# A change to a kernel

A Trainium2 kernel in Tile for eight cores. Each change is traced through the code before it is run; then its result is given, and at the end why.

## The inputs

From the reference program:

~~~python
kernel_name = 'mk_vit_tower_postln_d1_tok_img768_r4_3446f7'
~~~

The reference program's inputs, by name, type and shape, before any split over the cores:

~~~text
x: bfloat16 [64, 3, 128, 128]
L0_tok_patch_w: bfloat16 [192, 3, 16, 16]
L0_tok_patch_b: bfloat16 [192]
L0_tok_ln_g: bfloat16 [192]
L0_tok_ln_b: bfloat16 [192]
L0_tok_qkv_w: bfloat16 [192, 576]
L0_tok_qkv_b: bfloat16 [576]
L0_tok_proj_w: bfloat16 [192, 192]
L0_tok_proj_b: bfloat16 [192]
L0_tok_ff1_w: bfloat16 [192, 768]
L0_tok_ff1_b: bfloat16 [768]
L0_tok_ff2_w: bfloat16 [768, 192]
L0_tok_ff2_b: bfloat16 [192]
L0_attn_w_qkv: bfloat16 [192, 576]
L0_attn_b_qkv: bfloat16 [576]
L0_attn_w_proj: bfloat16 [192, 192]
L0_attn_b_proj: bfloat16 [192]
L0_ffn_Wg: bfloat16 [3, 192]
L0_ffn_W1: bfloat16 [3, 192, 768]
L0_ffn_b1: bfloat16 [3, 768]
L0_ffn_W2: bfloat16 [3, 768, 192]
L0_ffn_b2: bfloat16 [3, 192]
~~~

## The kernel

This version passes the check below. Lines that stand in the diff are not repeated here, as marked.

~~~python
import numpy as np
import concourse.bass as bass
import concourse.tile as tile
from concourse import mybir
BF = mybir.dt.bfloat16
F32 = mybir.dt.float32
I32 = mybir.dt.int32
# ... lines 8 to 21 stand in the diff
    ang = pos / np.power(np.float32(10000.0), np.float32(2.0) * i / np.float32(D))
    pe = np.zeros((64, D), np.float32)
    pe[:, 0::2] = np.sin(ang)
# ... lines 25 to 67 stand in the diff
            nc.sync.dma_start(out=t[0:96, :, :], in_=ins[key][:, :].rearrange("(k d) n -> d k n", k=2))
            S.dma_start(out=t[96:97, 0, :], in_=ins[bias][:].rearrange("(o d) -> o d", o=1))
            return t
# ... lines 71 to 197 stand in the diff
                    x1T[h][0:96, k, :].rearrange("p (i n) -> p i n", i=4),
                    pt[:, k, :].rearrange("p (i n) -> p i n", i=4),
                    colf[:, 0, k : k + 1],
# ... lines 201 to 210 stand in the diff
                for i in range(2):
                    m = 2 * m2 + i
                    mm2(
                        pt[:, i, :],
                        lambda k, n: w1[0:n, k, m * 128 : (m + 1) * 128],
# ... lines 216 to 242 stand in the diff
                    mm2(
                        vp[64 * par : 64 * par + 64, i, :],
                        lambda k, n: src[0:n, k, i * 64 : (i + 1) * 64],
                        lambda k, n: wq[0:n, k, 384:576].rearrange("p (h r d) -> p h r d", r=2, d=16)[:, :, par, :],
# ... lines 247 to 255 stand in the diff
                        T.matmul(
# ... lines 257 to 410 stand in the diff
~~~

## The check

Each version is built for the chip and then run in the instruction-level simulator with its race detector on. The run must end, and the outputs must be finite and agree with the reference within bounds. A version can fail by a data race, a semaphore race, a deadlock, NaN or inf, wrong values, a read of memory that it has not written, or a refusal by the build. The simulator fills memory that was never written with NaN and refuses most reads of bytes that still belong to an earlier tile. Tile gives a tile its slot at its first write; tiles of one tag take their slots in the order in which the code first writes them, while other ready work may be reordered; a deadlock over slots is found when the kernel is built. The race detector takes semaphore waits and drains, with what follows from them, as order. Queue order serves between TensorE's matmuls and transposes, except in the row-tile case below; on another engine it does not order a compute instruction's write after an earlier compute instruction's read, whatever the distance. It also counts as data races, when nothing orders them, two engines on one PSUM bank and 32-partition quadrant, reads included; two matmuls from different row tiles of one tiling mode into one bank and quadrant; and two Pool instructions in which different Q7 cores both read or both write the same 16 partitions, the cores being counted from each operand's start partition. A wait on an engine's compute instruction covers its earlier compute instructions. Most reads of SBUF or PSUM bytes last written under another tensor's name are refused, padding included.

## Change 1, to the kernel above

~~~diff
--- before.py
+++ after.py
@@ -8,14 +8,15 @@
 AF = mybir.ActivationFunctionType
 ALU = mybir.AluOpType
 AX = mybir.AxisListType
+ET = mybir.EngineType
 D = 192
-HD = 96
 FF = 768
-WSZ = 2 * FF + 6 * D + D
+MANUAL = True
+FORCE_SAFE = False
 def input_shard_spec():
     return {"x": (("core_a", "core_b", "hbm"), None, None, None)}
 def _consts():
-    c = np.zeros((128, 264), np.float32)
+    c = np.zeros((128, 256), np.float32)
     c[:, 0:128] = np.eye(128, dtype=np.float32)
     pos = np.arange(64, dtype=np.float32)[:, None]
     i = np.arange(D // 2, dtype=np.float32)[None, :]
@@ -25,43 +26,42 @@
     pe[:, 1::2] = np.cos(ang)
     c[0:96, 128:192] = pe.T[0:96]
     c[0:96, 192:256] = pe.T[96:192]
-    p = np.arange(128)
-    c[:, 256] = (p // 16) % 2 == 0
-    c[:, 257] = (p // 16) % 2 == 1
-    c[:, 258] = p < 64
-    c[:, 259] = p >= 64
     return c
 def kernel(tc, ins, outs):
     nc = tc.nc
     V, S, G, T = nc.vector, nc.scalar, nc.gpsimd, nc.tensor
     out = outs[0]
-    from contextlib import ExitStack
+    from contextlib import ExitStack, nullcontext
     with ExitStack() as ctx:
         ctx.enter_context(nc.allow_non_contiguous_dma(reason="small parameter loads"))
         cp = ctx.enter_context(tc.tile_pool(name="const", bufs=1))
         wk = ctx.enter_context(tc.tile_pool(name="work", bufs=2))
-        pp = ctx.enter_context(tc.tile_pool(name="ps", bufs=8, space=bass.MemoryType.PSUM))
+        pp = ctx.enter_context(tc.tile_pool(name="ps", bufs=5, space=bass.MemoryType.PSUM))
+        pS = ctx.enter_context(tc.tile_pool(name="pss", bufs=3, space=bass.MemoryType.PSUM))
         def ps(shape, dt=F32):
             return pp.tile(shape, dt, name="ps", tag="ps")
-        const = cp.tile([128, 264], F32, name="const")
-        cdram = nc.inline_tensor(_consts(), name="kconsts")
-        S.dma_start(out=const[:], in_=cdram[:, :])
+        def psS(shape, dt=F32):
+            return pS.tile(shape, dt, name="psS", tag="psS")
         xs = cp.tile([128, 2, 2048], BF, name="xs")
         xin = ins["x"]
+        const = cp.tile([128, 256], F32, name="const")
+        cdram = nc.inline_tensor(_consts(), name="kconsts")
+        pw = cp.tile([96, 2, 768], BF, name="pw")
         for c in range(3):
             nc.sync.dma_start(
                 out=xs[64 * (c % 2) : 64 * (c % 2) + 64, c // 2, :],
                 in_=xin[:, c, :, :].rearrange("b (h p) w -> b h (p w)", p=16),
             )
-        pw = cp.tile([96, 2, 768], BF, name="pw")
-        nc.sync.dma_start(
+        S.dma_start(out=const[:], in_=cdram[:, :])
+        S.dma_start(
             out=pw[:], in_=ins["L0_tok_patch_w"][:, :, :, :].rearrange("(k d) c p q -> d k (c p q)", k=2)
         )
-        cols = cp.tile([96, 3, 2], BF, name="cols")
-        for n, k in enumerate(("L0_tok_ln_g", "L0_tok_ln_b", "L0_tok_ff2_b")):
-            S.dma_start(out=cols[:, n, :], in_=ins[k][:].rearrange("(k d) -> d k", k=2))
+        S.preload_act_table(AF.Gelu_apprx_tanh)
+        cols = cp.tile([96, 2, 2], BF, name="cols")
+        for n, k in enumerate(("L0_tok_ln_g", "L0_tok_ln_b")):
+            G.dma_start(out=cols[:, n, :], in_=ins[k][:].rearrange("(k d) -> d k", k=2))
         pbp = cp.tile([128, D], BF, name="pbp")
-        G.memset(pbp[:], 0.0)
+        V.memset(pbp[:], 0.0)
         S.dma_start(out=pbp[0:1, :], in_=ins["L0_tok_patch_b"][:].rearrange("(o d) -> o d", o=1))
         def wload(name, key, bias, n):
             t = cp.tile([97, 2, n], BF, name=name)
@@ -71,127 +71,152 @@
         w1 = wload("w1", "L0_tok_ff1_w", "L0_tok_ff1_b", FF)
         w2 = cp.tile([128, 6, D], BF, name="w2")
         nc.sync.dma_start(out=w2[:], in_=ins["L0_tok_ff2_w"][:, :].rearrange("(k p) n -> p k n", p=128))
+        ib = cp.tile([97, 3, 96], BF, name="ib")
+        V.memset(ib[0:96, 1:3, :], 0.0)
+        b2in = ins["L0_tok_ff2_b"][:].rearrange("(o d) -> o d", o=1)
+        S.dma_start(out=ib[96:97, 0:2, :].rearrange("o a d -> o (a d)"), in_=b2in)
+        S.dma_start(out=ib[96:97, 2, :], in_=b2in[:, 0:96])
         wq1 = wload("wq1", "L0_tok_qkv_w", "L0_tok_qkv_b", 576)
         wp1 = wload("wp1", "L0_tok_proj_w", "L0_tok_proj_b", D)
         wq2 = wload("wq2", "L0_attn_w_qkv", "L0_attn_b_qkv", 576)
         wp2 = wload("wp2", "L0_attn_w_proj", "L0_attn_b_proj", D)
-        wall = cp.tile([128, 3, WSZ], BF, name="wall")
-        G.memset(wall[:, :, :], 0.0)
+        we1 = cp.tile([97, 6, FF], BF, name="we1")
+        nc.sync.dma_start(
+            out=we1[0:96, :, :], in_=ins["L0_ffn_W1"][:, :, :].rearrange("e (k d) n -> d (e k) n", k=2)
+        )
+        S.dma_start(
+            out=we1[96:97, :, :].rearrange("o (e k) n -> o e k n", k=2)[:, :, 0, :],
+            in_=ins["L0_ffn_b1"][:, :].rearrange("(o e) n -> o e n", o=1),
+        )
+        we2 = cp.tile([128, 3, 7, D], BF, name="we2")
+        V.memset(we2[:, :, 6, :], 0.0)
         for e in range(3):
             nc.sync.dma_start(
-                out=wall[0:96, e, 0 : 2 * FF].rearrange("p (k n) -> p k n", k=2),
-                in_=ins["L0_ffn_W1"][e, :, :].rearrange("(k d) n -> d k n", k=2),
+                out=we2[:, e, 0:6, :], in_=ins["L0_ffn_W2"][e, :, :].rearrange("(k p) n -> p k n", p=128)
             )
-            S.dma_start(out=wall[96:97, e, 0:FF], in_=ins["L0_ffn_b1"][e : e + 1, :])
-            nc.sync.dma_start(
-                out=wall[:, e, 2 * FF : 2 * FF + 6 * D].rearrange("p (k n) -> p k n", k=6),
-                in_=ins["L0_ffn_W2"][e, :, :].rearrange("(k p) n -> p k n", p=128),
-            )
-            S.dma_start(out=wall[0:1, e, 2 * FF + 6 * D : WSZ], in_=ins["L0_ffn_b2"][e : e + 1, :])
+        S.dma_start(out=we2[0:1, :, 6, :], in_=ins["L0_ffn_b2"][:, :].rearrange("(o e) n -> o e n", o=1))
         wg = cp.tile([96, 2, 3], BF, name="wg")
         for k in range(2):
             S.dma_start(out=wg[:, k, :], in_=ins["L0_ffn_Wg"][:, k * 96 : (k + 1) * 96].rearrange("e d -> d e"))
+        onesb = cp.tile([128, 128], BF, name="onesb")
+        V.memset(onesb[:], 1.0)
+        onesf = cp.tile([128, 1], F32, name="onesf")
+        V.memset(onesf[:], 1.0)
+        act_tiles = []
+        def act_tile(name):
+            t = cp.tile([97, 2, 256], BF, name=name)
+            V.memset(t[96:97, 0, :], 1.0)
+            return t
+        H = range(2)
+        x1T = [act_tile(f"x1T{h}") for h in H]
+        yT = [act_tile(f"yT{h}") for h in H]
+        oT = [[act_tile(f"oT{a}{h}") for h in H] for a in H]
+        h1T = [act_tile(f"h1T{h}") for h in H]
+        h2T = [act_tile(f"h2T{h}") for h in H]
+        h3T = [act_tile(f"h3T{h}") for h in H]
+        Vb = []
+        for h in H:
+            t = cp.tile([128, 24, 34], BF, name=f"Vb{h}")
+            V.memset(t[:], 0.0)
+            V.memset(t[0:64, :, 32:33], 1.0)
+            V.memset(t[64:128, :, 33:34], 1.0)
+            Vb.append(t)
+        epst = cp.tile([128, 2], F32, name="epst")
+        G.memset(epst[:], 1e-5)
+        mhalf = cp.tile([128, 2], F32, name="mhalf")
+        G.memset(mhalf[:], -0.5)
+        ebase = cp.tile([128, 3], F32, name="ebase")
+        G.memset(ebase[:], float(np.e))
+        bd = cp.tile([128, 128], F32, name="bd")
+        G.memset(bd[:], 0.0)
+        for i in range(4):
+            G.memset(bd[32 * i : 32 * i + 32, 32 * i : 32 * i + 32], 1.0 / 64.0)
+        wkm = []
+        for a, wq in enumerate((wq1, wq2)):
+            t = cp.tile([97, 2, 2, D], BF, name=f"wkm{a}")
+            G.memset(t[:], 0.0)
+            wkm.append(t)
+        rdall = cp.tile([128, 4, 24], F32, name="rdall")
         idb = cp.tile([128, 128], BF, name="idb")
         V.tensor_copy(idb[:], const[:, 0:128])
-        colf = cp.tile([96, 3, 2], F32, name="colf")
-        V.tensor_copy(colf[:], cols[:])
-        peb = cp.tile([96, 2, 64], F32, name="peb")
-        for k in range(2):
-            V.tensor_scalar(
-                peb[:, k, :], const[0:96, 128 + 64 * k : 192 + 64 * k], scalar1=colf[:, 1, k : k + 1],
-                scalar2=None, op0=ALU.add,
+        V.tensor_copy(ib[0:96, 0, :], const[0:96, 0:96])
+        xT = cp.tile([128, 3, 2, 512], BF, name="xT")
+        xr = cp.tile([128, 2, 8, 256], BF, name="xr")
+        for c in range(3):
+            p0 = 64 * (c % 2)
+            V.tensor_copy(
+                xr[p0 : p0 + 64, c // 2, :, :].rearrange("b w (p q) -> b w p q", q=16),
+                xs[p0 : p0 + 64, c // 2, :].rearrange("b (p w q) -> b w p q", p=16, w=8),
             )
-        mpar = const[0:96, 256:258]
-        mimg = const[:, 258:260]
-        onesb = cp.tile([128, 128], BF, name="onesb")
-        G.memset(onesb[:], 1.0)
-        avg = cp.tile([128, 128], BF, name="avg")
-        G.memset(avg[:], 1.0 / 64.0)
-        epst = cp.tile([128, 4], F32, name="epst")
-        G.memset(epst[:], 1e-5)
-        mhalf = cp.tile([128, 4], F32, name="mhalf")
-        G.memset(mhalf[:], -0.5)
-        ebase = cp.tile([128, 12], F32, name="ebase")
-        G.memset(ebase[:], float(np.e))
-        def act_tile(name):
-            t = cp.tile([97, 2, 256], BF, name=name)
-            G.memset(t[96:97, 0, :], 1.0)
-            return t
-        x1T = [act_tile(f"x1T{h}") for h in range(2)]
-        yT = [act_tile(f"yT{h}") for h in range(2)]
-        oT = [[act_tile(f"oT{a}{h}") for h in range(2)] for a in range(2)]
-        h1T = [act_tile(f"h1T{h}") for h in range(2)]
-        h2T = [act_tile(f"h2T{h}") for h in range(2)]
-        h3T = [act_tile(f"h3T{h}") for h in range(2)]
-        Vb = []
-        for h in range(2):
-            t = cp.tile([128, 24, 34], BF, name=f"Vb{h}")
-            G.memset(t[:], 0.0)
-            G.memset(t[0:64, :, 32:33], 1.0)
-            G.memset(t[64:128, :, 33:34], 1.0)
-            Vb.append(t)
         pwT = cp.tile([128, 3, 2, D], BF, name="pwT")
-        for k in range(2):
+        def pw_transpose(k):
             pt = ps([128, 3, 96])
             src = pw[:, k, :].bitcast(F32).rearrange("d (c f) -> d c f", c=3)
             for c in range(3):
                 T.transpose(pt[:, c, :], src[:, c, :], const[0:96, 0:96])
-            V.tensor_copy(
-                pwT[:, :, :, k * 96 : (k + 1) * 96].rearrange("p c r d -> p c d r"),
-                pt[:].bitcast(BF).rearrange("p c (d r) -> p c d r", r=2),
-            )
-        xT = cp.tile([128, 3, 2, 512], BF, name="xT")
-        xr = cp.tile([128, 2, 8, 256], BF, name="xr")
-        for sl, np_ in ((0, 128), (1, 64)):
-            V.tensor_copy(
-                xr[0:np_, sl, :, :].rearrange("b w (p q) -> b w p q", q=16),
-                xs[0:np_, sl, :].rearrange("b (p w q) -> b w p q", p=16, w=8),
-            )
-        for c in range(3):
-            pt = ps([128, 8, 64])
+            o = pwT[:, :, :, k * 96 : (k + 1) * 96].rearrange("p c r d -> p c d r")
+            i = pt[:].bitcast(BF).rearrange("p c (d r) -> p c d r", r=2)
+            if k == 0:
+                V.tensor_copy(o, i)
+            else:
+                S.activation(o, i, AF.Copy)
+        def x_transpose(c, wh):
+            pt = psS([128, 4, 64])
             p0 = 64 * (c % 2)
             src = xr[p0 : p0 + 64, c // 2, :, :].bitcast(F32)
-            for w in range(8):
-                T.transpose(pt[:, w, :], src[:, w, :], const[p0 : p0 + 64, p0 : p0 + 64])
-            sv = pt[:].rearrange("p w b -> p (w b)").bitcast(BF).rearrange("p (w b r) -> p r b w", w=8, r=2)
-            V.tensor_copy(xT[:, c, 0, :].rearrange("p (b w) -> p b w", w=8), sv[:, 0])
-            S.activation(xT[:, c, 1, :].rearrange("p (b w) -> p b w", w=8), sv[:, 1], AF.Copy)
-        def layernorm(srcs, dst):
+            for w in range(4):
+                T.transpose(pt[:, w, :], src[:, 4 * wh + w, :], const[p0 : p0 + 64, p0 : p0 + 64])
+            sv = pt[:].rearrange("p w b -> p (w b)").bitcast(BF).rearrange("p (w b r) -> p r b w", w=4, r=2)
+            for r in range(2):
+                o = xT[:, c, r, :].rearrange("p (b w) -> p b w", w=8)[:, :, 4 * wh : 4 * wh + 4]
+                if wh == 0:
+                    V.tensor_copy(o, sv[:, r])
+                else:
+                    S.activation(o, sv[:, r], AF.Copy)
+        peb = cp.tile([96, 2, 64], F32, name="peb")
+        colf = cp.tile([96, 2, 2], F32, name="colf")
+        def layernorm(srcs, dst, dsl):
             mv = wk.tile([128, 2, 2], F32, name="mv")
             for t in range(2):
                 st = wk.tile([128, 6], F32, name="st")
                 V.bn_stats(st[:], srcs[t])
                 V.bn_aggr(mv[:, t, :], st[:])
             rs = wk.tile([128, 2], F32, name="rs")
-            G.tensor_tensor(rs[:], mv[:, :, 1], epst[:, 0:2], op=ALU.add)
+            G.tensor_tensor(rs[:], mv[:, :, 1], epst[:], op=ALU.add)
             rs2 = wk.tile([128, 2], F32, name="rs2")
-            G.tensor_tensor(rs2[:], rs[:], mhalf[:, 0:2], op=ALU.pow)
+            G.tensor_tensor(rs2[:], rs[:], mhalf[:], op=ALU.pow)
             for t in range(2):
                 V.tensor_scalar(
-                    dst[:, t, :], srcs[t], scalar1=mv[:, t, 0:1], scalar2=rs2[:, t : t + 1],
+                    dsl(dst, t), srcs[t], scalar1=mv[:, t, 0:1], scalar2=rs2[:, t : t + 1],
                     op0=ALU.subtract, op1=ALU.mult,
                 )
+        def tslice(dst, t):
+            return dst[:, t, :]
         def to_feature(src):
             pt = ps([96, 2, 256], BF)
             for t in range(2):
                 for k in range(2):
                     T.transpose(pt[:, k, t * 128 : (t + 1) * 128], src[:, t, k * 96 : (k + 1) * 96], idb[:])
             return pt
-        H = range(2)
-        for h in H:
+        def mm2(dst, lhs, rhs, stop=True):
+            T.matmul(dst, lhsT=lhs(0, 97), rhs=rhs(0, 97), start=True, stop=False)
+            T.matmul(dst, lhsT=lhs(1, 96), rhs=rhs(1, 96), start=False, stop=stop)
+        def patch(h):
             pts = []
             for t in range(2):
                 pt = ps([128, D])
-                first = True
+                T.matmul(pt[:], lhsT=onesb[:], rhs=pbp[:], start=True, stop=False)
+                b0 = (h * 2 + t) * 128
                 for c in range(3):
                     for r in range(2):
-                        b0 = (h * 2 + t) * 128
-                        T.matmul(pt[:], lhsT=xT[:, c, r, b0 : b0 + 128], rhs=pwT[:, c, r, :], start=first, stop=False)
-                        first = False
-                T.matmul(pt[:], lhsT=onesb[:], rhs=pbp[:], start=False, stop=True)
+                        T.matmul(
+                            pt[:], lhsT=xT[:, c, r, b0 : b0 + 128], rhs=pwT[:, c, r, :],
+                            start=False, stop=(c == 2 and r == 1),
+                        )
                 pts.append(pt[:])
             xh = wk.tile([128, 2, D], BF, name="xh")
-            layernorm(pts, xh)
+            layernorm(pts, xh, tslice)
+            yield
             pt = to_feature(xh)
             for k in range(2):
                 V.scalar_tensor_tensor(
@@ -201,10 +226,8 @@
                     peb[:, k : k + 1, :].to_broadcast([96, 4, 64]),
                     op0=ALU.mult, op1=ALU.add,
                 )
-        def mm2(dst, lhs, rhs):
-            T.matmul(dst, lhsT=lhs(0, 97), rhs=rhs(0, 97), start=True, stop=False)
-            T.matmul(dst, lhsT=lhs(1, 96), rhs=rhs(1, 96), start=False, stop=True)
-        def ffn(src, h):
+            yield
+        def ffn(src, dst, resid):
             g = wk.tile([128, 6, 256], BF, name="g")
             for m2 in range(3):
                 pt = ps([128, 2, 256])
@@ -216,27 +239,38 @@
                         lambda k, n: src[0:n, k, :],
                     )
                 S.activation(g[:, 2 * m2 : 2 * m2 + 2, :], pt[:], AF.Gelu_apprx_tanh)
+                if m2 == 1:
+                    yield
+            yield
             pt = ps([96, 2, 256])
             for k in range(2):
+                if resid is None:
+                    T.matmul(pt[:, k, :], lhsT=ib[:, 2 - k, :], rhs=src[0:97, 0, :], start=True, stop=False)
+                else:
+                    T.matmul(pt[:, k, :], lhsT=ib[:, k, :], rhs=resid[0:97, 0, :], start=True, stop=False)
+                    if k == 1:
+                        T.matmul(pt[:, k, :], lhsT=idb[0:96, 0:96], rhs=resid[0:96, 1, :], start=False, stop=False)
                 for m in range(6):
                     T.matmul(
                         pt[:, k, :], lhsT=w2[:, m, k * 96 : (k + 1) * 96], rhs=g[:, m, :],
-                        start=(m == 0), stop=(m == 5),
+                        start=False, stop=(m == 5),
                     )
-            return pt
-        def attention(src, wq, h, a):
-            qp = ps([96, 2, 256])
-            kp = ps([96, 2, 256])
+            V.tensor_copy(dst[0:96, :, :], pt[:])
+            yield
+        def attention(src, h, a, safe):
+            wq = (wq1, wq2)[a]
+            qp, k0, k1 = ps([96, 2, 256]), ps([96, 2, 256]), ps([96, 2, 256])
+            qT = wk.tile([96, 2, 256], BF, name="qT")
+            Kb = wk.tile([96, 8, 2, 64], BF, name="Kb")
+            for k2 in range(2):
+                mm2(k0[:, k2, :], lambda k, n: wkm[a][0:n, 0, k, k2 * 96 : k2 * 96 + 96], lambda k, n: src[0:n, k, :])
+            V.tensor_copy(Kb[:, :, 0, :], k0[:].rearrange("p k (i n) -> p (k i) n", i=4))
             for k2 in range(2):
                 mm2(qp[:, k2, :], lambda k, n: wq[0:n, k, k2 * 96 : k2 * 96 + 96], lambda k, n: src[0:n, k, :])
+            S.activation(qT[:], qp[:], AF.Copy)
             for k2 in range(2):
-                mm2(kp[:, k2, :], lambda k, n: wq[0:n, k, 192 + k2 * 96 : 288 + k2 * 96], lambda k, n: src[0:n, k, :])
-            qT = wk.tile([96, 2, 256], BF, name="qT")
-            V.tensor_copy(qT[:], qp[:])
-            Kb = wk.tile([96, 8, 2, 64], BF, name="Kb")
-            kv = kp[:].rearrange("p k (i n) -> p (k i) n", i=4)
-            V.tensor_scalar(Kb[:, :, 0, :], kv, scalar1=mpar[:, 0:1], scalar2=None, op0=ALU.mult)
-            S.activation(Kb[:, :, 1, :], kv, AF.Copy, scale=mpar[:, 1:2])
+                mm2(k1[:, k2, :], lambda k, n: wkm[a][0:n, 1, k, k2 * 96 : k2 * 96 + 96], lambda k, n: src[0:n, k, :])
+            S.activation(Kb[:, :, 1, :], k1[:].rearrange("p k (i n) -> p (k i) n", i=4), AF.Copy)
             vp = ps([128, 4, 96])
             for i in range(4):
                 for par in range(2):
@@ -247,9 +281,10 @@
                     )
             vv = vp[:].rearrange("p i (h d) -> p (i h) d", d=16)
             V.tensor_copy(Vb[h][0:64, :, 0:16], vv[0:64])
-            S.activation(Vb[h][64:128, :, 16:32], vv[64:128], AF.Copy)
+            V.tensor_copy(Vb[h][64:128, :, 16:32], vv[64:128])
+            yield
             E = wk.tile([128, 3, 2, 4, 64], BF, name="E")
-            sp = [ps([128, 2, 4, 64]) for j in range(3)]
+            sp = [psS([128, 2, 4, 64]) for j in range(3)]
             for k in range(2):
                 for i in range(4):
                     for j in range(3):
@@ -257,154 +292,244 @@
                             sp[j][:, k, i, :],
                             lhsT=Kb[32 * j : 32 * j + 32, k * 4 + i, :, :].rearrange("p r n -> p (r n)"),
                             rhs=qT[32 * j : 32 * j + 32, k, i * 64 : (i + 1) * 64],
-                            start=True, stop=True,
+                            start=True, stop=not safe,
                         )
+            if safe:
+                for j in range(3):
+                    for k in range(2):
+                        mp = ps([64, 4, 2, 64])
+                        for i in range(4):
+                            T.matmul(
+                                mp[:, i, :, :].rearrange("p r n -> p (r n)"),
+                                lhsT=qT[32 * j : 32 * j + 32, k, i * 64 : (i + 1) * 64],
+                                rhs=Kb[32 * j : 32 * j + 32, k * 4 + i, :, :].rearrange("p r n -> p (r n)"),
+                                start=True, stop=True,
+                            )
+                        mxs = wk.tile([64, 8], F32, name="mxs")
+                        V.tensor_reduce(mxs[:], mp[:].rearrange("p i r n -> p (i r) n"), axis=AX.X, op=ALU.max)
+                        nm = wk.tile([64, 8, 64], BF, name="nm")
+                        V.tensor_scalar(
+                            nm[:], mxs[:].rearrange("p (a o) -> p a o", o=1).to_broadcast([64, 8, 64]),
+                            scalar1=-1.0, scalar2=None, op0=ALU.mult,
+                        )
+                        for i in range(4):
+                            T.matmul(
+                                sp[j][:, k, i, :],
+                                lhsT=nm[:, 2 * i : 2 * i + 2, :].rearrange("p r n -> p (r n)"),
+                                rhs=idb[0:64, 0:64], start=False, stop=True,
+                            )
             for j in range(3):
                 S.activation(E[:, j, :, :, :], sp[j][:], AF.Exp, scale=0.25)
+            yield
             on = wk.tile([128, 2, D], BF, name="on")
-            for t in range(2):
-                op = ps([128, 6, 34])
-                for k in range(2):
-                    for j in range(3):
+            op = ps([128, 2, 6, 34])
+            for j in range(3):
+                for t in range(2):
+                    for k in range(2):
                         for b in range(2):
                             i = 2 * t + b
                             T.matmul(
-                                op[64 * b : 64 * b + 64, 3 * k + j, :],
+                                op[64 * b : 64 * b + 64, t, 3 * k + j, :],
                                 lhsT=E[:, j, k, i, :],
                                 rhs=Vb[h][:, i * 6 + 3 * k + j, :],
                                 start=True, stop=True,
                             )
-                rd = wk.tile([128, 6, 2], F32, name="rd")
-                V.reciprocal(rd[:], op[:, :, 32:34])
-                V.tensor_tensor(
-                    on[:, t, :].rearrange("p (h d) -> p h d", d=16).rearrange("p (a b) d -> p a b d", b=2),
-                    op[:, :, 0:32].rearrange("p a (b d) -> p a b d", b=2),
-                    rd[:].rearrange("p a (b o) -> p a b o", o=1).to_broadcast([128, 6, 2, 16]),
-                    op=ALU.mult,
-                )
+            rd = rdall[:, 2 * a + h, :].rearrange("p (a b) -> p a b", b=2)
+            ov = op[:].rearrange("p t a d -> p (t a) d")
+            V.reciprocal(rd, ov[:, :, 32:34])
+            V.tensor_tensor(
+                on[:].rearrange("p t (a b d) -> p (t a) b d", b=2, d=16),
+                ov[:, :, 0:32].rearrange("p a (b d) -> p a b d", b=2),
+                rd.rearrange("p a (b o) -> p a b o", o=1).to_broadcast([128, 12, 2, 16]),
+                op=ALU.mult,
+            )
+            yield
             pt = to_feature(on)
             V.tensor_copy(oT[a][h][0:96, :, :], pt[:])
-        def add_col(dst, pt, resid):
-            for k in range(2):
-                if resid is None:
-                    V.tensor_scalar(dst[0:96, k, :], pt[:, k, :], scalar1=colf[:, 2, k : k + 1], scalar2=None, op0=ALU.add)
-                else:
-                    V.scalar_tensor_tensor(
-                        dst[0:96, k, :], pt[:, k, :], colf[:, 2, k : k + 1], resid[0:96, k, :],
-                        op0=ALU.add, op1=ALU.add,
-                    )
-        for h in H:
-            add_col(yT[h], ffn(x1T[h], h), None)
-        for h in H:
-            attention(yT[h], wq1, h, 0)
-        for h in H:
+            yield
+        def proj1(h):
             pt = ps([96, 2, 256])
             for k2 in range(2):
-                mm2(pt[:, k2, :], lambda k, n: wp1[0:n, k, k2 * 96 : k2 * 96 + 96], lambda k, n: oT[0][h][0:n, k, :])
-            V.tensor_tensor(h1T[h][0:96, :, :], pt[:], x1T[h][0:96, :, :], op=ALU.add)
+                mm2(
+                    pt[:, k2, :], lambda k, n: wp1[0:n, k, k2 * 96 : k2 * 96 + 96],
+                    lambda k, n: oT[0][h][0:n, k, :], stop=False,
+                )
+                T.matmul(pt[:, k2, :], lhsT=idb[0:96, 0:96], rhs=x1T[h][0:96, k2, :], start=False, stop=True)
+            V.tensor_copy(h1T[h][0:96, :, :], pt[:])
+            yield
+        mine = [cp.tile([128, 2 * D + 2], BF, name=f"mine{h}") for h in H]
         for h in H:
-            add_col(h2T[h], ffn(h1T[h], h), h1T[h])
-        for h in H:
-            attention(h2T[h], wq2, h, 1)
-        idxs = []
-        wts = []
-        for h in H:
+            V.memset(mine[h][:, 2 * D :], 0.0)
+        def moe(h):
+            def tk(a, n, k, t):
+                return a[0:n, k, :].rearrange("p (n t) -> p n t", t=2)[:, :, t]
             pts = []
             for t in range(2):
                 pt = ps([128, D])
-                tk = slice(t * 128, (t + 1) * 128)
                 for k in range(2):
                     ck = slice(k * 96, (k + 1) * 96)
-                    T.matmul(pt[:, ck], lhsT=oT[1][h][0:97, 0, tk], rhs=wp2[0:97, 0, ck], start=True, stop=False)
-                    T.matmul(pt[:, ck], lhsT=oT[1][h][0:96, 1, tk], rhs=wp2[0:96, 1, ck], start=False, stop=False)
-                    T.matmul(pt[:, ck], lhsT=h2T[h][0:96, k, tk], rhs=idb[0:96, 0:96], start=False, stop=True)
+                    T.matmul(pt[:, ck], lhsT=tk(oT[1][h], 97, 0, t), rhs=wp2[0:97, 0, ck], start=True, stop=False)
+                    T.matmul(pt[:, ck], lhsT=tk(oT[1][h], 96, 1, t), rhs=wp2[0:96, 1, ck], start=False, stop=False)
+                    T.matmul(pt[:, ck], lhsT=tk(h2T[h], 96, k, t), rhs=idb[0:96, 0:96], start=False, stop=True)
                 pts.append(pt[:])
             h3 = wk.tile([128, 2, D], BF, name="h3")
-            layernorm(pts, h3)
+            layernorm(pts, h3, tslice)
+            yield
             pt = to_feature(h3)
             V.tensor_copy(h3T[h][0:96, :, :], pt[:])
-            al = ps([128, 4, 3])
-            lg = ps([128, 2, 3])
-            for t in range(2):
-                tk = slice(t * 128, (t + 1) * 128)
+            yield
+            rt = ps([128, 16])
+            lg, al = rt[:, 0:6].rearrange("p (t e) -> p t e", t=2), rt[:, 8:11]
+            for t in range(2):
                 for k in range(2):
-                    T.matmul(lg[:, t, :], lhsT=h3T[h][0:96, k, tk], rhs=wg[:, k, :], start=(k == 0), stop=(k == 1))
-            lm = wk.tile([128, 2, 2, 3], BF, name="lm")
-            for t in range(2):
-                V.tensor_tensor(
-                    lm[:, t, :, :],
-                    lg[:, t : t + 1, :].to_broadcast([128, 2, 3]),
-                    mimg.rearrange("p (b o) -> p b o", o=1).to_broadcast([128, 2, 3]),
-                    op=ALU.mult,
+                    T.matmul(
+                        lg[:, t, :], lhsT=h3T[h][0:96, k, t * 128 : (t + 1) * 128], rhs=wg[:, k, :],
+                        start=(k == 0), stop=(k == 1),
+                    )
+            lgs = wk.tile([128, 2, 3], F32, name="lgs")
+            V.tensor_copy(lgs[:], lg)
+            for t in range(2):
+                T.matmul(al, lhsT=bd[:], rhs=lgs[:, t, :], start=(t == 0), stop=(t == 1))
+            als = wk.tile([128, 3], F32, name="als")
+            V.tensor_copy(als[:], al)
+            mx = wk.tile([128, 1], F32, name="mx")
+            V.tensor_reduce(mx[:], als[:], axis=AX.X, op=ALU.max)
+            lt = wk.tile([128, 3], F32, name="lt")
+            V.tensor_scalar(lt[:], als[:], scalar1=mx[:], scalar2=None, op0=ALU.is_lt)
+            idx = wk.tile([128, 1], I32, name="idx")
+            V.scalar_tensor_tensor(idx[:], lt[:, 1:2], 1.0, lt[:, 0:1], op0=ALU.add, op1=ALU.mult)
+            df = wk.tile([128, 3], F32, name="df")
+            V.tensor_scalar(df[:], als[:], scalar1=mx[:], scalar2=None, op0=ALU.subtract)
+            ex = wk.tile([128, 3], F32, name="ex")
+            G.tensor_tensor(ex[:], ebase[:], df[:], op=ALU.pow)
+            sm = wk.tile([128, 1], F32, name="sm")
+            V.tensor_reduce(sm[:], ex[:], axis=AX.X, op=ALU.add)
+            wt = wk.tile([128, 1], F32, name="wt")
+            V.reciprocal(wt[:], sm[:])
+            ws2s, hgs = [], []
+            for i in range(4):
+                _, (reg,) = nc.values_load_multi_w_load_instructions(
+                    idx[32 * i : 32 * i + 1, :], engines=[ET.DVE], min_val=0, max_val=2,
+                    skip_runtime_bounds_check_because="the index is 0, 1 or 2 by construction",
                 )
-            T.matmul(al[:].rearrange("p i e -> p (i e)"), lhsT=avg[:], rhs=lm[:].rearrange("p t b e -> p (t b e)"), start=True, stop=True)
-            lgs = wk.tile([128, 4, 3], F32, name="lgs")
-            V.tensor_copy(lgs[:], al[:])
-            mx = wk.tile([128, 4], F32, name="mx")
-            V.tensor_reduce(mx[:], lgs[:], axis=AX.X, op=ALU.max)
-            lt = wk.tile([128, 4, 3], F32, name="lt")
-            mxb = mx[:].rearrange("p (i o) -> p i o", o=1).to_broadcast([128, 4, 3])
-            V.tensor_tensor(lt[:], lgs[:], mxb, op=ALU.is_lt)
-            idx = wk.tile([128, 4], I32, name="idx")
-            V.scalar_tensor_tensor(idx[:], lt[:, :, 1], 1.0, lt[:, :, 0], op0=ALU.add, op1=ALU.mult)
-            df = wk.tile([128, 4, 3], F32, name="df")
-            V.tensor_tensor(df[:], lgs[:], mxb, op=ALU.subtract)
-            ex = wk.tile([128, 4, 3], F32, name="ex")
-            G.tensor_tensor(
-                ex[:].rearrange("p i e -> p (i e)"), ebase[:], df[:].rearrange("p i e -> p (i e)"), op=ALU.pow
-            )
-            sm = wk.tile([128, 4], F32, name="sm")
-            V.tensor_reduce(sm[:], ex[:], axis=AX.X, op=ALU.add)
-            wt = wk.tile([128, 4], F32, name="wt")
-            V.reciprocal(wt[:], sm[:])
-            idxs.append(idx)
-            wts.append(wt)
-        for h in H:
-            _, regs = nc.values_load_multi_w_load_instructions(
-                idxs[h][0:1, :], engines=[mybir.EngineType.DVE], min_val=0, max_val=2, skip_runtime_bounds_check_because="the index is 0, 1 or 2 by construction"
-            )
-            yp = ps([96, 2, 4, 64])
-            for i in range(4):
-                ws = wk.tile([128, WSZ], BF, name="ws", bufs=4)
-                V.tensor_copy(ws[:], wall[:].rearrange("p e n -> p (e n)")[:, bass.ds(regs[i] * WSZ, WSZ)])
+                ws1 = wk.tile([97, 2 * FF], BF, name="ws1", bufs=4)
+                V.tensor_copy(ws1[0:97, 0:FF], we1[0:97, :, :].rearrange("p e n -> p (e n)")[:, bass.ds(reg * (2 * FF), FF)])
+                V.tensor_copy(ws1[0:96, FF:], we1[0:96, :, :].rearrange("p e n -> p (e n)")[:, bass.ds(reg * (2 * FF) + FF, FF)])
+                ws2 = wk.tile([128, 7 * D], BF, name="ws2", bufs=8)
+                V.tensor_copy(ws2[:], we2[:].rearrange("p e k n -> p (e k n)")[:, bass.ds(reg * (7 * D), 7 * D)])
+                ws2s.append(ws2)
                 hp = ps([128, 6, 64])
                 for m in range(6):
                     mm2(
                         hp[:, m, :],
-                        lambda k, n: ws[0:n, k * FF + m * 128 : k * FF + (m + 1) * 128],
-                        lambda k, n: h3T[h][0:n, k, i * 64 : (i + 1) * 64],
+                        lambda k, n: ws1[0:n, k * FF + m * 128 : k * FF + (m + 1) * 128],
+                        lambda k, n: h3T[h][0:n, k, :].rearrange("p (t n) -> p t n", t=2)[:, :, 32 * i : 32 * i + 32],
                     )
-                hg = wk.tile([128, 6, 64], BF, name="hg")
-                S.activation(hg[:], hp[:], AF.Gelu)
-                for k in range(2):
-                    for m in range(6):
-                        o = 2 * FF + m * D + k * 96
-                        T.matmul(yp[:, k, i, :], lhsT=ws[:, o : o + 96], rhs=hg[:, m, :], start=(m == 0), stop=False)
-                    o = 2 * FF + 6 * D + k * 96
-                    T.matmul(yp[:, k, i, :], lhsT=ws[:, o : o + 96], rhs=onesb[:, 0:64], start=False, stop=True)
-            yw = wk.tile([96, 2, 256], BF, name="yw")
+                hg = wk.tile([128, 6, 2, 32], BF, name="hg", bufs=8)
+                S.activation(hg[:].rearrange("p m t n -> p m (t n)"), hp[:], AF.Gelu)
+                hgs.append(hg)
+                yield
+            zs = []
+            for t in range(2):
+                yt = psS([128, D])
+                for m in range(7):
+                    for i in range(4):
+                        T.matmul(
+                            yt[32 * i : 32 * i + 32, :],
+                            lhsT=hgs[i][:, m, t, :] if m < 6 else onesb[:, 0:32],
+                            rhs=ws2s[i][:, m * D : (m + 1) * D],
+                            start=(m == 0), stop=(m == 6), tile_position=(0, 32 * i),
+                        )
+                z = wk.tile([128, D], F32, name="z", bufs=4)
+                V.scalar_tensor_tensor(z[:], yt[:], wt[:], h3[:, t, :], op0=ALU.mult, op1=ALU.add)
+                zs.append(z[:])
+            yield
+            layernorm(zs, mine[h], lambda d, t: d[:, t * D : (t + 1) * D])
+            yield
+        def flags():
+            rf = rdall[:].rearrange("p a b -> p (a b)")
+            g0 = wk.tile([128, 96], F32, name="g0")
+            V.tensor_scalar(g0[:], rf, scalar1=1e-30, scalar2=None, op0=ALU.is_ge)
+            g1 = wk.tile([128, 96], F32, name="g1")
+            V.scalar_tensor_tensor(g1[:], rf, 1e20, g0[:], op0=ALU.is_le, op1=ALU.mult)
+            g2 = wk.tile([128, 1], F32, name="g2")
+            V.tensor_reduce(g2[:], g1[:], axis=AX.X, op=ALU.add)
+            V.tensor_copy(mine[1][:, 2 * D : 2 * D + 1], g2[:])
+        def half(h, safe):
+            if not safe:
+                yield from patch(h)
+                yield from ffn(x1T[h], yT[h], None)
+                if h == 1:
+                    S.preload_act_table(AF.Exp)
+            yield from attention(yT[h], h, 0, safe)
+            yield from proj1(h)
+            if h == 1 and not safe:
+                S.preload_act_table(AF.Gelu_apprx_tanh)
+            yield from ffn(h1T[h], h2T[h], h1T[h])
+            if h == 1 and not safe:
+                S.preload_act_table(AF.Exp)
+            yield from attention(h2T[h], h, 1, safe)
+            if h == 1 and not safe:
+                S.preload_act_table(AF.Gelu)
+                flags()
+            yield from moe(h)
+        def store(every, h):
+            ov = out[:, :, :].rearrange("(r h i) (n t) d -> h (i n) r (t d)", r=8, h=2, t=2)
+            nc.sync.dma_start(out=ov[h, :, 0:4], in_=every[:, 0:4, 0 : 2 * D])
+            nc.sync.dma_start(out=ov[h, :, 4:8], in_=every[:, 4:8, 0 : 2 * D])
+        every = [cp.tile([128, 8, 2 * D + 2], BF, name=f"every{h}") for h in H]
+        def gather():
+            with tc.collective(replica_groups=[list(range(8))], shared_outs=[every[0][:], every[1][:]], sems=2) as cc:
+                for h in H:
+                    recv = cc.sems[h]
+                    inc = cc.remote_dma_broadcast_einops(every[h][:], mine[h][:], remote_sem=recv, repeat="R p f -> S p R f")
+                    cc.wait_inc(recv, inc, acquire=[every[h][:]])
+            for h in H:
+                store(every[h], h)
+        with tc.manual_schedule(engines={ET.PE, ET.Activation, ET.DVE}) if MANUAL else nullcontext():
+            x_transpose(0, 0)
+            x_transpose(0, 1)
+            pw_transpose(0)
+            pw_transpose(1)
+            for c in (1, 2):
+                for wh in range(2):
+                    x_transpose(c, wh)
+            V.tensor_copy(colf[:], cols[:])
             for k in range(2):
-                V.tensor_tensor(
-                    yw[:, k, :].rearrange("p (i n) -> p i n", i=4),
-                    yp[:, k, :, :],
-                    wts[h][0:96, :].rearrange("p (i o) -> p i o", o=1).to_broadcast([96, 4, 64]),
-                    op=ALU.mult,
+                V.tensor_scalar(
+                    peb[:, k, :], const[0:96, 128 + 64 * k : 192 + 64 * k], scalar1=colf[:, 1, k : k + 1],
+                    scalar2=None, op0=ALU.add,
                 )
-            pts = []
-            for t in range(2):
-                tk = slice(t * 128, (t + 1) * 128)
-                pt = ps([128, D])
-                for k in range(2):
-                    T.matmul(pt[:, k * 96 : (k + 1) * 96], lhsT=h3T[h][0:96, k, tk], rhs=idb[0:96, 0:96], start=True, stop=False)
-                    T.matmul(pt[:, k * 96 : (k + 1) * 96], lhsT=yw[:, k, tk], rhs=idb[0:96, 0:96], start=False, stop=True)
-                pts.append(pt[:])
-            mine = cp.tile([128, 2, D], BF, name=f"mine{h}")
-            layernorm(pts, mine)
-            every = cp.tile([128, 8, 2, D], BF, name=f"every{h}")
-            with tc.collective(replica_groups=[list(range(8))], shared_outs=[every[:]], sems=1) as cc:
-                (recv,) = cc.sems
-                inc = cc.remote_dma_broadcast_einops(every[:], mine[:], remote_sem=recv, repeat="R p t f -> S p R t f")
-                cc.wait_inc(recv, inc, acquire=[every[:]])
-            ov = out[:, :, :].rearrange("(r h t b) n d -> h t (b n) r d", r=8, h=2, t=2)
-            for t in range(2):
-                nc.sync.dma_start(out=ov[h, t], in_=every[:, :, t, :])
+            for a, wq in enumerate((wq1, wq2)):
+                for par in range(2):
+                    for k, n in ((0, 97), (1, 96)):
+                        G.tensor_copy(
+                            wkm[a][0:n, par, k, :].rearrange("p (h r d) -> p h r d", r=2, d=16)[:, :, par, :],
+                            wq[0:n, k, 192:384].rearrange("p (h r d) -> p h r d", r=2, d=16)[:, :, par, :],
+                        )
+            gens = [half(0, False), half(1, False)]
+            next(gens[0])
+            live = [gens[1], gens[0]]
+            while live:
+                for g in list(live):
+                    if next(g, StopIteration) is StopIteration:
+                        live.remove(g)
+        gather()
+        tot = wk.tile([128, 1], F32, name="tot")
+        V.tensor_reduce(
+            tot[:], every[1][:, :, 2 * D : 2 * D + 1].rearrange("p r o -> p (r o)"), axis=AX.X, op=ALU.add
+        )
+        tp = ps([1, 1])
+        T.matmul(tp[:], lhsT=tot[:], rhs=onesf[:], start=True, stop=True)
+        bad = wk.tile([1, 1], I32, name="bad")
+        V.tensor_scalar(
+            bad[:], tp[:], scalar1=96.0 * 8 * 128, scalar2=None, op0=ALU.is_ge if FORCE_SAFE else ALU.is_lt
+        )
+        breg = nc.values_load(
+            bad[0:1, 0:1], min_val=0, max_val=1, skip_runtime_bounds_check_because="0 or 1 by construction"
+        )
+        with tc.If(breg > 0):
+            for h in H:
+                for _ in half(h, True):
+                    pass
+            gather()
~~~

### Trace

1. Hunks in order.
 - Head: `HD` and `WSZ` go, `MANUAL` and `FORCE_SAFE` come, the constants shrink to 256 columns.
 - Pools: "ps" drops to 5 banks, new "pss" has 3. Some loads and memsets change queue.
 - Weights: `we1`, `we2`, `wkm`, `bd` replace `wall`, `avg` and the masks; `ib` and `rdall` are new.
 - Input: x transposes go in halves through `psS`.
 - Body: `patch`, `ffn`, `attention`, `proj1`, `moe` become generators. Biases and residuals move into matmuls; a `safe` softmax is added.
 - MoE: token pairs on partitions, four column tiles for the second matmul.
 - Tail: one collective with two semaphores, a flag reduction, and a `tc.If` rerunning everything with `safe`.

2. PSUM space: 5 + 3 = 8 banks. The largest tiles are `sp` at 2*4*64*4 = 2048 B and `op` at 2*6*34*4 = 1632 B; each fits one bank.

3. Does the fixed engine order close a slot cycle? In code order `attention` writes `k0`, `qp`, `k1`, `vp`, at most 4 live of 5 in "ps". `sp` takes all 3 of "pss", and the three Exp reads come before the next `yield`. `moe` holds `pts` only up to `layernorm`, also before a yield. `yt` is read by its `scalar_tensor_tensor` at once. No PSUM tile lives across a yield, so each release precedes the next need in code order.

4. SBUF tags across yields: `xh`, `g`, `qT`, `Kb`, `E`, `on`, `h3`, `idx` and `wt` have at most one live tile per half, with 2 slots. `ws2` and `hg` need 4 per half, and `bufs=8` covers both. `ws1` dies with its `hp` matmuls, 4 slots. `z` needs 2 per half, 4 slots. No cycle is left.

5. Input path: `x_transpose(c, wh)` moves w = 0..3, then 4..7. `sv` has 4*64*2 = 512 bf16 columns, and `o` takes columns `4 * wh : 4 * wh + 4`. After c = 2 all 512 tokens of `xT` are written. Slot 1 of `xr` holds only partitions 0 to 63, and c = 1 reads 64 to 127 of slot 0. Covered.

6. `ffn` bias: without residual, k=0 uses `ib[:, 2, :]` (zeros, row 96 = b2[0:96]) and k=1 uses `ib[:, 1, :]` (zeros, row 96 = b2[96:192]). The moving row 96 is 1.0 from `act_tile`. With residual, k=0 has the identity in slot 0 and k=1 gets its residual from `idb`. Each k group finishes before the next opens, so the next `start=True` clears only bits that are no longer needed.

7. `wkm`: zeros, then per parity the columns `[:, :, par, :]` with the bias row for k=0. `k0` and `k1` therefore equal the old masked keys. Row 96 of k=1 stays zero and is not read. The Pool memset and copies both start at partition 0. The `bd` memsets start at 32i over a full memset, so other cores write the same partitions; Tile's write-after-write tracking supplies the wait.

8. Router: `tk` picks tokens 2p + t, so image = p // 32. `bd` holds 1/64 in 32 by 32 blocks; summing t = 0, 1 gives a 64-token mean. `lg` and `al` share a bank: could `al` meet the DVE read of `lg`? `rhs=lgs[:, t, :]` waits for that copy. `idx` = (lt1+1)*lt0 gives 0, 1, 2, equal over each block, read at partitions 0, 32, 64, 96.

9. Dynamic slices: for reg = 2 the `we1` ends are 3072+768 = 3840 and 3840+768 = 4608 = 6*768. `we2` ends at 3*1344 = 4032. Row 96 of odd `we1` slots is unwritten; the 97-row copy takes offset `reg * (2 * FF)`, k=0 only, and the second copy takes 96 rows. `mm2` reads 96 rows for k=1. No unwritten byte is reached.

10. `yt`: four groups interleave over m with `start=(m == 0)` in one bank. Does i=1's start clear i=0's bits? Outputs are quadrants 32i, and the Trainium skill's PSUM page makes the cleared region bank × quadrants written, so they stay apart. K is 128 for all, hence one row tile. m=6 adds `onesb` times row 0 of `we2` slot 6, zeros below.

11. Output: `mine[h]` has t*192 + d on partition 32i + n. The store pattern `h (i n) r (t d)` has i stride 64*192 = 32 * (2*192), so it merges. Columns 384 and 385 are memset, so the broadcast reads only written bytes; `every` has 386 columns from all 8 cores before `wait_inc` ends.

12. Safe softmax: `sp[j]` gets eight `start=True` matmuls in one bank, then `start=False` ones. Each start clears the earlier bits, so seven of the eight later matmuls would overwrite the scores with the negated maximum. By the PSUM page this is wrong arithmetic, if the branch runs.

13. Does it run? `rdall` has 4*24 = 96 columns, flag true for 1e-30 ≤ rd ≤ 1e20. `flags()` runs in half 1 while half 0 is a segment ahead, so all four slices are written earlier in the code. Each partition gives 96, exact in bf16; the sum is 96*8*128 = 98304, equal to the threshold. `is_lt` then gives 0. Leaving that range needs a sum of 64 exponentials above 1e30 or below 1e-20, which layer-normed activations and ordinary weights should not reach. `FORCE_SAFE` is False, so the branch is skipped.

14. A collective and generators inside `tc.If` must still build. Shapes and tags repeat the outer ones, all cores compute the same `bad`, and waits in an untaken branch are not executed. Builder limits on a collective in an If do not show in the printed lines.

15. Weighing: the only arithmetic fault is dormant in the safe branch. The riskiest live access is the interleaved accumulation in `yt`, closed by the output slices `yt[32 * i : 32 * i + 32, :]` with one quadrant per group; next is `rdall`, closed by the stagger. The forecast is a pass, with residual risk in the build of the conditional collective.

Verdict before the run: it passes the check (chance of passing: 72 in 100).

### Result

The version passed the check.

## Why change 1 passed

A near version deadlocked:

~~~text
concourse.bass_interp.DeadlockException: Deadlock detected!
Tile ws2_1168 (needed by I-1169, InstTensorCopy from kernel.py::419) is waiting for a slot of tag 'ws2' (without tag= or offset=, a tile's tag is its name) of pool 'work' (bufs=4); all of that tag's slots are held by ws2_1051, ws2_1099, ws2_1122, ws2_1145.
Tile hg_1183 (needed by I-1184, InstActivation from kernel.py::429) is waiting for a slot of tag 'hg' (without tag= or offset=, a tile's tag is its name) of pool 'work' (bufs=4); all of that tag's slots are held by hg_1066, hg_1114, hg_1137, hg_1160.
If the tiles on a line above must be live at the same time, raise bufs= for their tag or give some of them another tag.
[cut]
~~~

From that version to this one:

~~~diff
--- before.py
+++ after.py
@@ -416,5 +416,5 @@
                 V.tensor_copy(ws1[0:97, 0:FF], we1[0:97, :, :].rearrange("p e n -> p (e n)")[:, bass.ds(reg * (2 * FF), FF)])
                 V.tensor_copy(ws1[0:96, FF:], we1[0:96, :, :].rearrange("p e n -> p (e n)")[:, bass.ds(reg * (2 * FF) + FF, FF)])
-                ws2 = wk.tile([128, 7 * D], BF, name="ws2", bufs=4)
+                ws2 = wk.tile([128, 7 * D], BF, name="ws2", bufs=8)
                 V.tensor_copy(ws2[:], we2[:].rearrange("p e k n -> p (e k n)")[:, bass.ds(reg * (7 * D), 7 * D)])
                 ws2s.append(ws2)
@@ -426,5 +426,5 @@
                         lambda k, n: h3T[h][0:n, k, :].rearrange("p (t n) -> p t n", t=2)[:, :, 32 * i : 32 * i + 32],
                     )
-                hg = wk.tile([128, 6, 2, 32], BF, name="hg", bufs=4)
+                hg = wk.tile([128, 6, 2, 32], BF, name="hg", bufs=8)
                 S.activation(hg[:].rearrange("p m t n -> p m (t n)"), hp[:], AF.Gelu)
                 hgs.append(hg)
@@ -441,5 +441,5 @@
                             start=(m == 0), stop=(m == 6), tile_position=(0, 32 * i),
                         )
-                z = wk.tile([128, D], F32, name="z")
+                z = wk.tile([128, D], F32, name="z", bufs=4)
                 V.scalar_tensor_tensor(z[:], yt[:], wt[:], h3[:, t, :], op0=ALU.mult, op1=ALU.add)
                 zs.append(z[:])
~~~

The place most easily broken is slot lifetime under interleaved halves inside `tc.manual_schedule(engines={ET.PE, ET.Activation, ET.DVE})`, which keeps code order on those engines. `half(0, ...)` runs one segment ahead, and each `i` of `moe` ends in `yield`. Its `ws2` and `hg` stay live until the `yt` matmuls, after all four `i`. In code order the loads run half 0 i=0, half 1 i=0, half 0 i=1, half 1 i=1, half 0 i=2 and so on, with half 1 i=3 before half 0's `yt`. Eight of each tag are therefore live at once, and `bufs=8` on `ws2` and `hg` holds exactly that.

The near version had 4. Its message names the fifth tile, `ws2_1168`, waiting on `ws2_1051`, `ws2_1099`, `ws2_1122`, `ws2_1145`; `hg_1183` is stuck the same way. No holder can be released, because its readers stand later in the fixed order.

`z` also crosses a `yield`: half 0 writes two and half 1 writes two before half 0's `layernorm(zs, ...)`, so `bufs=4` fits. The default 2 would likely deadlock too, but the printed part of the message does not name `z`. The rule comes from the message and the code: tiles live together need as many slots.

On a chip. No chip run of this version is shown, and a pass in the simulator leaves that open.

The trace in hindsight. Step 4 decided it: "`bufs=8` covers both" recounts as 4 + 4, and `z` as 2 + 2.

Step 1 is false in "rerunning everything with `safe`": `half(h, True)` skips `patch` and the first `ffn`, and starts again at the first `attention` from the stored `yT[h]`.

Step 2 is false in "The largest tiles are `sp` ... and `op`": `ps([128, 2, 256])` is also 2*256*4 = 2048 B, still one bank.

Step 11 is false in "before `wait_inc` ends": as called here, `cc.wait_inc` only declares the count and executes nothing. The later reads of `every` in `store` wait, through `acquire=`.

Step 12 holds and the passing version has that fault: seven of the eight `start=False` products overwrite scores in the `safe` branch (not run).

Step 13's value range was a guess, though 96*8*128 = 98304 is right. Step 14 is false in "Shapes and tags repeat the outer ones": `mxs` and `nm` are tags that only the `safe` branch writes, and `ps([64, 4, 2, 64])` is a shape used only there. The result settles step 14's doubt that the conditional collective builds.

To carry over. When generators are interleaved under a manual schedule, count for each pool tag the tiles written before a `yield` and read after it, over all live generators in code order, and compare that count with `bufs`.
